# A change to a kernel

A Trainium2 kernel in Tile for eight cores. Each change is traced through the code before it is run; then its result is given, and at the end why.

## The inputs

From the reference program:

~~~python
kernel_name = 'mk_macaron_d1_jaxref_r8_b2c473'
_drawn_inputs = setup_float32
def setup_float32(seed: int=0):
    np.random.seed(seed)
    _w = jnp.asarray
    def _L0_attn_setup():
        import jax, jax.numpy as jnp
        import numpy as np
        HIDDEN = 512
        HEAD_DIM = 128
        N_Q_HEADS = 32
        N_KV_HEADS = 8
        SLIDING_WINDOW = 128
        ROPE_THETA = 10000.0
        BATCH, SEQ = (1, 256)
        def _rope(t, pos):
            d = t.shape[-1]
            half = d // 2
            inv_freq = ROPE_THETA ** (-jnp.arange(half, dtype=jnp.float32) / half)
            ang = pos[:, None].astype(jnp.float32) * inv_freq[None, :]
            cos = jnp.cos(ang)[None, :, None, :]
            sin = jnp.sin(ang)[None, :, None, :]
            t1, t2 = (t[..., :half], t[..., half:])
            return jnp.concatenate([t1 * cos - t2 * sin, t1 * sin + t2 * cos], axis=-1)
        key = jax.random.key(0)
        ks = jax.random.split(key, 5)
        w_scale = HIDDEN ** (-0.5)
        return {'x': jax.random.normal(ks[0], (BATCH, SEQ, HIDDEN), jnp.float32), 'wq': jax.random.normal(ks[1], (HIDDEN, N_Q_HEADS * HEAD_DIM), jnp.float32) * w_scale, 'wk': jax.random.normal(ks[2], (HIDDEN, N_KV_HEADS * HEAD_DIM), jnp.float32) * w_scale, 'wv': jax.random.normal(ks[3], (HIDDEN, N_KV_HEADS * HEAD_DIM), jnp.float32) * w_scale, 'wo': jax.random.normal(ks[4], (N_Q_HEADS * HEAD_DIM, HIDDEN), jnp.float32) * w_scale}
    _L0_attn_in = _L0_attn_setup()
    def _L0_ffn_setup():
        import jax, jax.numpy as jnp
        import numpy as np
        B, S, D, O, E, R = (2, 512, 512, 512, 8, 16)
        TOP_K = 2
        SCALING = 32.0 / 16.0
        key = jax.random.key(0)
        k = jax.random.split(key, 6)
        x = jax.random.normal(k[0], (B, S, D), dtype=jnp.float32)
        W_base = jax.random.normal(k[1], (O, D), dtype=jnp.float32) * 0.02
        b_base = jax.random.normal(k[2], (O,), dtype=jnp.float32) * 0.02
        W_router = jax.random.normal(k[3], (E, D), dtype=jnp.float32) * 0.01
        lora_A = jax.random.normal(k[4], (E, R, D), dtype=jnp.float32) * (1.0 / np.sqrt(D))
        lora_B = jax.random.normal(k[5], (E, O, R), dtype=jnp.float32) * 0.02
        return {'x': x, 'W_base': W_base, 'b_base': b_base, 'W_router': W_router, 'lora_A': lora_A, 'lora_B': lora_B}
    _L0_ffn_in = _L0_ffn_setup()
    _d = {'L0_attn_x': _L0_attn_in['x'], 'L0_attn_wq': _L0_attn_in['wq'], 'L0_attn_wk': _L0_attn_in['wk'], 'L0_attn_wv': _L0_attn_in['wv'], 'L0_attn_wo': _L0_attn_in['wo'], 'L0_ffn_W_base': _L0_ffn_in['W_base'], 'L0_ffn_b_base': _L0_ffn_in['b_base'], 'L0_ffn_W_router': _L0_ffn_in['W_router'], 'L0_ffn_lora_A': _L0_ffn_in['lora_A'], 'L0_ffn_lora_B': _L0_ffn_in['lora_B']}
    _x0 = _d['L0_attn_x']
    _d['L0_attn_x'] = jax.random.normal(jax.random.fold_in(jax.random.key(0), 1), (4, 256, 512), dtype=_x0.dtype)
    del _x0
    return _d
def setup_float32(seed=0):
    import zlib
    import numpy as np
    out = dict(_drawn_inputs(seed))
    spreads = {}
    factors = {}
    for name, (base, spread) in spreads.items():
        noise = np.random.default_rng([zlib.crc32(name.encode()), seed]).standard_normal(out[name].shape)
        drawn = base * np.exp(spread * noise) if base else spread * noise
        out[name] = jnp.asarray(drawn.astype(out[name].dtype))
    for name, factor in factors.items():
        out[name] = (out[name] * factor).astype(out[name].dtype)
    return out
def setup_inputs():
    return {k: jnp.asarray(v).astype(jnp.bfloat16) for k, v in setup_float32(0).items()}
~~~

## The kernel

This version passes the check below.

~~~python
import numpy as np
from concourse import bass, mybir
from concourse.masks import make_identity
from concourse.libnrt import (
    PhysicalAddress,
    get_dma_mask_from_physical,
    logical_to_physical_core_id,
)
F32 = mybir.dt.float32
BF16 = mybir.dt.bfloat16
U32 = mybir.dt.uint32
U16 = mybir.dt.uint16
ALU = mybir.AluOpType
ACTF = mybir.ActivationFunctionType
AX = mybir.AxisListType
POOL = mybir.EngineType.Pool
D = 512
NH = 16
NG = 4
EPS = 1e-5
NEG = -1.0e30
def input_shard_spec():
    b = ("core_a", "core_b")
    return {
        "L0_attn_x": (b, None, None),
        "L0_attn_wq": (None, "hbm"),
        "L0_attn_wk": (None, "hbm"),
        "L0_attn_wv": (None, "hbm"),
        "L0_attn_wo": ("hbm", None),
    }
def _bf16(a):
    import ml_dtypes
    return np.ascontiguousarray(a).astype(ml_dtypes.bfloat16)
def _tables():
    half = 64
    inv = 10000.0 ** (-np.arange(half, dtype=np.float64) / half)
    ang = np.arange(256, dtype=np.float64)[None, :] * inv[:, None]
    cos = np.concatenate([np.cos(ang), np.cos(ang)], 0)
    sin = np.concatenate([np.sin(ang), -np.sin(ang)], 0)
    sm = 128 ** -0.5
    i = np.arange(128)
    low = i[None, :] <= i[:, None]
    rope = np.concatenate([cos, sin, cos * sm, sin * sm], 1)
    masks = np.concatenate([np.ones((128, 128)), low.T.astype(np.float64), np.where(low, 0.0, NEG)], 1)
    return _bf16(np.concatenate([rope, masks], 1)), (~low).astype(np.uint16)
def _phys(arm, rank):
    base = arm.logical - arm.logical % 8
    return logical_to_physical_core_id(base + rank, arm.node_id_4, trn_type="TRN2")
def _route(arm, src, dst):
    ps, pd = _phys(arm, src), _phys(arm, dst)
    return PhysicalAddress.from_phys(pd), get_dma_mask_from_physical(ps, pd)
def kernel(tc, ins, outs):
    from contextlib import ExitStack
    nc = tc.nc
    x_d = ins["L0_attn_x"]
    wq_d, wk_d, wv_d, wo_d = (ins["L0_attn_" + n] for n in ("wq", "wk", "wv", "wo"))
    wb_d, bb_d, wr_d = ins["L0_ffn_W_base"], ins["L0_ffn_b_base"], ins["L0_ffn_W_router"]
    la_d, lb_d = ins["L0_ffn_lora_A"], ins["L0_ffn_lora_B"]
    out = outs[0]
    tabs, mask_u = _tables()
    tab_t = nc.inline_tensor(tabs, name="rope_and_masks")
    msk_t = nc.inline_tensor(mask_u, name="prev_mask")
    with ExitStack() as st:
        sb = st.enter_context(tc.sbuf_pool(name="sb", bufs=1))
        wk_ = st.enter_context(tc.sbuf_pool(name="work", bufs=2))
        ps = st.enter_context(tc.psum_pool(name="ps", bufs=1))
        def work(shape, dt, tag, bufs=None):
            kw = {} if bufs is None else {"bufs": bufs}
            return wk_.tile(shape, dt, tag=tag, name=tag, **kw)
        def psum(shape, tag, dt=F32):
            return ps.tile(shape, dt, tag=tag, name=tag, bufs={"q": 2, "s": 3, "t": 1, "o": 1, "y": 1}[tag])
        fin = [sb.tile([128, 3, D // 2], BF16, name=f"fin{i}") for i in range(4)]
        rcv = [sb.tile([128, D], BF16, name=f"rcv{t}") for t in range(2)]
        idn = sb.tile([128, 128], BF16, name="idn")
        hot = sb.tile([128, 256], BF16, name="hot")
        nc.vector.memset(hot[:], 0.5)
        make_identity(nc, idn[:])
        for f in fin:
            nc.vector.memset(f[:], 0.0)
        cc = st.enter_context(
            tc.collective(
                replica_groups=[list(range(8))],
                shared_outs=[*(f[:] for f in fin), rcv[0][:], rcv[1][:]],
                sems=6,
            )
        )
        x_sb = sb.tile([128, 2, D], BF16, name="x_sb")
        wb_sb = sb.tile([128, 4, D], BF16, name="wb_sb")
        la_sb = sb.tile([128, D], BF16, name="la_sb")
        wr_sb = sb.tile([8, D], BF16, name="wr_sb")
        bb_bc = sb.tile([128, D], BF16, name="bb_bc")
        lb_sb = sb.tile([128, 4, 8, 16], BF16, name="lb_sb")
        ctab = sb.tile([128, 4 * 256 + 3 * 128], BF16, name="ctab")
        msk = sb.tile([128, 128], U16, name="msk")
        wk_sb = sb.tile([128, 4, D], BF16, name="wk_sb")
        wv_sb = sb.tile([128, 4, D], BF16, name="wv_sb")
        wq_sb = sb.tile([128, 4, 2048], BF16, name="wq_sb")
        wo_sb = sb.tile([128, NH, D], BF16, name="wo_sb")
        def load_wq(q):
            nc.sync.dma_start(
                out=wq_sb[:, :, q * 512 : (q + 1) * 512],
                in_=wq_d[:, q * 512 : (q + 1) * 512].rearrange("(k p) n -> p k n", p=128),
            )
        def load_wo(q):
            nc.sync.dma_start(
                out=wo_sb[:, q * 4 : (q + 1) * 4, :],
                in_=wo_d[q * 512 : (q + 1) * 512, :].rearrange("(h p) n -> p h n", p=128),
            )
        nc.sync.dma_start(out=x_sb[:, 0, :], in_=x_d[0, 0:128, :])
        nc.sync.dma_start(out=la_sb[:], in_=la_d[:, :, :].rearrange("e r d -> (e r) d"))
        nc.sync.dma_start(out=wb_sb[:], in_=wb_d[:, :].rearrange("(c p) d -> p c d", p=128))
        nc.sync.dma_start(out=bb_bc[:], in_=bb_d[:].rearrange("(a o) -> a o", a=1).to_broadcast([128, D]))
        nc.sync.dma_start(out=x_sb[:, 1, :], in_=x_d[0, 128:256, :])
        for c in range(4):
            nc.sync.dma_start(out=lb_sb[:, c], in_=lb_d[:, c * 128 : (c + 1) * 128, :].rearrange("e p r -> p e r"))
        nc.sync.dma_start(out=wk_sb[:], in_=wk_d[:, :].rearrange("(k p) n -> p k n", p=128))
        nc.sync.dma_start(out=ctab[:], in_=tab_t[:, :])
        load_wq(0)
        nc.sync.dma_start(out=wv_sb[:], in_=wv_d[:, :].rearrange("(k p) n -> p k n", p=128))
        load_wq(1)
        load_wq(2)
        load_wo(0)
        nc.sync.dma_start(out=msk[:], in_=msk_t[:, :])
        load_wq(3)
        load_wo(1)
        load_wo(2)
        load_wo(3)
        def bcast(a, n):
            return a.rearrange("p (o s) -> p o s", o=1).to_broadcast([128, n, a.shape[-1]])
        def rope_tab(j, t):
            return ctab[:, j * 256 + t * 128 : j * 256 + (t + 1) * 128]
        ONELOW, ADDM = ctab[:, 1024:1280], ctab[:, 1280:1408]
        IDN = idn[:]
        nc.gpsimd.dma_start(out=wr_sb[:], in_=wr_d[:, :])
        nc.scalar.preload_act_table_set("natural_log_exp_and_others")
        iota = sb.tile([128, 8], F32, name="iota")
        nc.gpsimd.iota(iota[:], [[1, 8]], base=0, channel_multiplier=0, allow_small_or_imprecise_dtypes=True)
        iota_u = sb.tile([128, 8], U32, name="iota_u")
        nc.gpsimd.iota(iota_u[:], [[1, 8]], base=0, channel_multiplier=0)
        cb = sb.tile([128, 2], F32, name="cb")
        nc.vector.memset(cb[:, 0:1], EPS)
        nc.vector.memset(cb[:, 1:2], 1.0)
        wbT = sb.tile([128, 4, D], BF16, name="wbT")
        aT = sb.tile([128, 4, 136], BF16, name="aT")
        bT = sb.tile([128, D], BF16, name="bT")
        bh = sb.tile([128, D], F32, name="bh")
        na = sb.tile([128, 136], F32, name="na")
        aTc = sb.tile([128, 4, 136], BF16, name="aTc")
        ncw = sb.tile([128, D], F32, name="ncw")
        wbTc = sb.tile([128, 4, D], BF16, name="wbTc")
        def keep_warm(n, cols=256, bank="y"):
            pt = psum([128, 512], bank)
            for _ in range(n):
                nc.tensor.matmul(pt[:, 0:cols], hot[:, 0:128], hot[:, 0:cols], start=True, stop=True)
        def stats(src, tag):
            mv = moments(src, tag)
            return mv, rstd(mv, tag)
        def moments(src, tag):
            s6 = work([128, 6], F32, "s6" + tag)
            mv = work([128, 2], F32, "mv" + tag)
            nc.vector.bn_stats(s6[:], src)
            nc.vector.bn_aggr(mv[:], s6[:])
            return mv
        def rstd(mv, tag):
            rs = work([128, 1], F32, "rs" + tag)
            nc.scalar.activation(rs[:], mv[:, 1:2], ACTF.Ln, bias=cb[:, 0:1])
            nc.scalar.activation(rs[:], rs[:], ACTF.Exp, scale=-0.5)
            return rs
        def transpose_z(z, dst, banks, first=0):
            n = 4 // len(banks)
            for b, tag in enumerate(banks):
                pt = psum([128, n, 128], tag, BF16)
                for k in range(n):
                    c = (b * n + k) * 128
                    nc.tensor.transpose(pt[:, k, :], z[:, c : c + 128], IDN)
                (nc.vector.tensor_copy if b != first else nc.scalar.copy)(dst[:, b * n : (b + 1) * n], pt[:])
        class Ffn:
            def __init__(self, xin, xbias, xout, tag, banks, wa=aT, wb=wbT):
                self.wa, self.wb = wa, wb
                self.xin, self.xbias, self.xout, self.tag = xin, xbias, xout, tag
                self.bz, self.bh, self.bt, self.bb = banks
            def stat(self):
                self.moments()
                self.rstd()
            def moments(self):
                self.mv = moments(self.xin, self.tag)
            def rstd(self):
                self.rs = rstd(self.mv, self.tag)
            def center(self):
                self.z = work([128, D], BF16, "z", bufs=3)
                nc.vector.tensor_scalar(self.z[:], self.xin, self.mv[:, 0:1], None, ALU.subtract)
            def norm(self, first=0):
                self.zT = work([128, 4, 128], BF16, "zT")
                transpose_z(self.z, self.zT[:], self.bz, first)
            def turn(self, copy):
                self.zT = work([128, 4, 128], BF16, "zT")
                n = 4 // len(self.bz)
                for b, tag in enumerate(self.bz):
                    pt = psum([128, n, 128], tag, BF16)
                    for k in range(n):
                        c = (b * n + k) * 128
                        nc.tensor.transpose(pt[:, k, :], self.xin[:, c : c + 128], IDN)
                    copy(self.zT[:, b * n : (b + 1) * n], pt[:])
            def route(self):
                self.ph = ph = psum([128, 136], self.bh)
                for k in range(4):
                    nc.tensor.matmul(ph[:], self.zT[:, k, :], self.wa[:, k, :], start=k == 0, stop=k == 3)
            def top2(self):
                ph = self.ph
                lg = work([128, 8], F32, "lg")
                mx = work([128, 8], F32, "mx")
                mi = work([128, 8], U32, "mi")
                mf = work([128, 2], F32, "mf")
                dl = work([128, 1], F32, "dl")
                w1 = work([128, 1], F32, "w1")
                e2 = work([128, 8], F32, "e2")
                df = work([128, 8], F32, "df")
                we = work([128, 8], F32, "we")
                nc.vector.tensor_copy(lg[:], ph[:, 128:136])
                nc.vector.max(mx[:], lg[:])
                nc.vector.tensor_sub(dl[:], mx[:, 1:2], mx[:, 0:1])
                self.r = lg, mx, mi, mf, w1, e2, df, we
                self.dl = dl
            def soft(self, recip=False):
                w1 = self.r[4]
                nc.scalar.activation(w1[:], self.dl[:], ACTF.Exp, scale=self.rs[:])
                if not recip:
                    nc.scalar.activation(w1[:], w1[:], ACTF.Ln, bias=cb[:, 1:2])
                    nc.scalar.activation(w1[:], w1[:], ACTF.Exp, scale=-1.0)
            def gate(self, between=None):
                lg, mx, mi, mf, w1, e2, df, we = self.r
                nc.vector.max_index(mi[:], mx[:], lg[:])
                if between:
                    between()
                e12 = work([128, 2, 8], F32, "e12")
                nc.vector.tensor_tensor(
                    e12[:],
                    bcast(iota_u[:], 2),
                    mi[:, 0:2].rearrange("p (a o) -> p a o", o=1).to_broadcast([128, 2, 8]),
                    ALU.is_equal,
                )
                nc.vector.tensor_sub(df[:], e12[:, 0, :], e12[:, 1, :])
                self.r = *self.r[:5], e12[:, 1, :], df, we
            def index(self):
                lg, mx, mi = self.r[:3]
                nc.vector.max_index(mi[:], mx[:], lg[:])
            def gate_pool(self):
                lg, mx, mi, mf, w1, e2, df, we = self.r
                e1 = work([128, 8], F32, "e1")
                nc.gpsimd.tensor_copy(mf[:], mi[:, 0:2])
                nc.gpsimd.tensor_scalar(e2[:], iota[:], mf[:, 1:2], None, ALU.is_equal)
                nc.gpsimd.tensor_scalar(e1[:], iota[:], mf[:, 0:1], None, ALU.is_equal)
                nc.gpsimd.tensor_sub(df[:], e1[:], e2[:])
                self.r = *self.r[:5], e2[:], df, we
            def weigh(self, recip=False):
                lg, mx, mi, mf, w1, e2, df, we = self.r
                if recip:
                    nc.vector.tensor_scalar_add(w1[:], w1[:], 1.0)
                    nc.vector.reciprocal(w1[:], w1[:])
                nc.vector.scalar_tensor_tensor(we[:], df[:], w1[:], self.r[5], ALU.mult, ALU.add)
                self.scale_lora()
            def scale_lora(self):
                ph, we = self.ph, self.r[-1]
                self.hw = hw = work([128, 8, 16], BF16, "hw")
                nc.vector.tensor_mul(
                    hw[:],
                    ph[:, 0:128].rearrange("p (e r) -> p e r", e=8),
                    we[:].rearrange("p (e o) -> p e o", o=1).to_broadcast([128, 8, 16]),
                )
            def base(self, ks=range(4)):
                if 0 in ks:
                    self.pb = psum([128, D], self.bb)
                for k in ks:
                    nc.tensor.matmul(self.pb[:], self.zT[:, k, :], self.wb[:, k, :], start=k == 0, stop=False)
            def lora(self):
                self.lora_turn()
                self.lora_copy()
            def lora_turn(self):
                self.pt = psum([128, 128], self.bt, BF16)
                nc.tensor.transpose(self.pt[:], self.hw[:].rearrange("p e r -> p (e r)"), IDN)
            def lora_copy(self):
                self.hT = work([128, 128], BF16, "hT")
                nc.scalar.copy(self.hT[:], self.pt[:])
            def base_half(self, i):
                pb = psum([128, 256], "q")
                for k in range(4):
                    nc.tensor.matmul(pb[:], self.zT[:, k, :], self.wb[:, k, i * 256 : i * 256 + 256], start=k == 0, stop=False)
                return pb
            def finish_half(self, i, pb):
                cols = slice(i * 256, i * 256 + 256)
                nc.tensor.matmul(pb[:], self.hT[:], bT[:, cols], start=False, stop=True)
                nc.vector.scalar_tensor_tensor(x3h[i][:], pb[:], self.rs[:], self.xbias[:, cols], ALU.mult, ALU.add)
            def last_product(self):
                nc.tensor.matmul(self.pb[:], self.hT[:], bT[:], start=False, stop=True)
            def finish_pool(self, dst):
                t0 = work([128, 256], F32, "t0")
                nc.scalar.activation(t0[:], self.pb[:, 0:256], ACTF.Identity, scale=self.rs[:])
                nc.gpsimd.tensor_add(dst, t0[:], self.xbias[:, 0:256])
            def finish_dve(self, dst):
                nc.vector.scalar_tensor_tensor(dst, self.pb[:, 256:512], self.rs[:], self.xbias[:, 256:512], ALU.mult, ALU.add)
            def finish(self):
                nc.tensor.matmul(self.pb[:], self.hT[:], bT[:], start=False, stop=True)
                nc.vector.scalar_tensor_tensor(self.xout, self.pb[:], self.rs[:], self.xbias, ALU.mult, ALU.add)
        x1 = [sb.tile([128, D], F32, name=f"x1_{t}") for t in range(2)]
        x2 = [sb.tile([128, D], BF16, name=f"x2_{t}") for t in range(2)]
        x3_0 = sb.tile([128, D], BF16, name="x3_0")
        x3l = [x3_0[:, i * 256 : i * 256 + 256] for i in range(2)]
        xb = [sb.tile([128, D], F32, name=f"xb_{t}") for t in range(2)]
        xc = [sb.tile([128, D], F32, name=f"xc_{t}") for t in range(2)]
        z2T = [sb.tile([128, 4, 128], BF16, name=f"z2T_{t}") for t in range(2)]
        kr = [sb.tile([128, NG, 128], BF16, name=f"kr_{t}") for t in range(2)]
        v0 = sb.tile([128, D], BF16, name="v0")
        dv = sb.tile([128, D], BF16, name="dv")
        n2 = {}
        mv2 = {}
        def stat2(t):
            mv2[t] = moments(x1[t][:], "n")
        def rstd2(t):
            n2[t] = mv2[t], rstd(mv2[t], "n")
        z2 = {}
        def center2(t):
            mv, rs = n2[t]
            z2[t] = work([128, D], BF16, "z", bufs=3)
            nc.vector.tensor_scalar(z2[t][:], x1[t][:], mv[:, 0:1], rs[:], ALU.subtract, ALU.mult)
        def norm2(t, banks):
            transpose_z(z2[t], z2T[t][:], banks)
        class Rope:
            def __init__(self, t, dst, tab):
                self.cos, self.sin = bcast(rope_tab(tab, t), 4), bcast(rope_tab(tab + 1, t), 4)
                self.dst = dst
            def evac(self, pq):
                self.qb = work([128, 4, 128], BF16, "qb", bufs=3)
                nc.scalar.copy(self.qb[:], pq[:])
            def low(self, eng):
                self.rb = work([128, 4, 128], BF16, "rb", bufs=4)
                eng.tensor_mul(self.rb[0:64], self.qb[64:128], self.sin[64:128])
            def high(self, eng):
                eng.tensor_mul(self.rb[64:128], self.qb[0:64], self.sin[0:64])
            def cosine(self):
                self.ra = work([128, 4, 128], BF16, "ra", bufs=4)
                nc.vector.tensor_mul(self.ra[:], self.qb[:], self.cos)
            def add(self):
                nc.vector.tensor_add(self.dst, self.ra[:], self.rb[:])
        def project(pq, w, c0, t, heads):
            for hh in heads:
                c = c0 + hh * 128
                for k in range(4):
                    nc.tensor.matmul(pq[:, hh, :], w[:, k, c : c + 128], z2T[t][:, k, :], start=k == 0, stop=k == 3)
        rk = [Rope(t, kr[t][:], 2) for t in range(2)]
        def K(t, bank):
            pk = psum([128, 4, 128], bank)
            project(pk, wk_sb, 0, t, range(4))
            rk[t].evac(pk)
        def V(t, bank):
            pv = psum([128, D], bank)
            for k in range(4):
                nc.tensor.matmul(pv[:], z2T[t][:, k, :], wv_sb[:, k, :], start=k == 0, stop=k == 3)
            if t == 0:
                nc.scalar.copy(v0[:], pv[:])
            else:
                nc.vector.tensor_sub(dv[:], pv[:], v0[:])
        qr, pq, rq, pn, pT, oT, sc, nm, pe, ls = {}, {}, {}, {}, {}, {}, {}, {}, {}, {}
        def Q(u, half):
            t, g = divmod(u, 4)
            if half == 0:
                pq[u] = psum([128, 4, 128], "q")
            project(pq[u], wq_sb, g * 512, t, range(half * 2, half * 2 + 2))
            if half == 1:
                qr[u] = work([128, 4, 128], BF16, "qr", bufs=4)
                rq[u] = Rope(t, qr[u][:], 0)
                rq[u].evac(pq[u])
        def S(j):
            t, pr = divmod(j, 8)
            g = pr // 2
            u = j // 2
            q = qr[u]
            hs = (pr % 2) * 2
            if t == 0:
                s = psum([128, 2, 128], "s")
                nc.tensor.matmul(s[:], IDN, bcast(ADDM, 2), start=True, stop=False, skip_group_check=True)
                for hh in range(2):
                    nc.tensor.matmul(s[:, hh, :], q[:, hs + hh, :], kr[0][:, g, :], start=False, stop=True, skip_group_check=True)
                sc[j] = s[:]
            else:
                s = psum([128, 2, 256], "s")
                for hh in range(2):
                    for b in range(2):
                        nc.tensor.matmul(s[:, hh, b * 128 : (b + 1) * 128], q[:, hs + hh, :], kr[b][:, g, :], start=True, stop=True)
                sc[j] = s[:, :, 128:256]
                sc[j, 0] = s[:, :, 0:128]
        def M0(j):
            if j >= 8:
                nc.vector.copy_predicated(sc[j], bcast(msk[:], 2), sc[j, 0])
        def M1(j):
            nm[j] = work([128, 2], F32, "nm", bufs=4)
            nc.vector.tensor_reduce(nm[j][:], sc[j], AX.X, ALU.max, negate=True)
        def E(j):
            pe[j] = work([128, 2, 128], BF16, "p", bufs=4)
            ls[j] = work([128, 2], F32, "l", bufs=4)
            for hh in range(2):
                nc.scalar.activation(
                    pe[j][:, hh, :], sc[j][:, hh, :], ACTF.Exp, bias=nm[j][:, hh : hh + 1], accum_out=ls[j][:, hh : hh + 1]
                )
        def N(j):
            if j >= 16:
                return
            ri = work([128, 2], F32, "ri", bufs=4)
            nc.vector.reciprocal(ri[:], ls[j][:])
            pn[j] = work([128, 2, 128], BF16, "pn", bufs=4)
            nc.gpsimd.tensor_mul(pn[j][:], pe[j][:], ri[:].rearrange("p (a o) -> p a o", o=1).to_broadcast([128, 2, 128]))
        def T(j):
            t = j // 8
            pt = psum([128, 2, 128], "q" if j > 8 and j % 2 else "t", BF16)
            for hh in range(2):
                nc.tensor.transpose(pt[:, hh, :], pn[j][:, hh, :], IDN)
            pT[j] = work([128, t + 1, 2, 128], BF16, f"pT{t}", bufs=3)
            if t == 0:
                nc.vector.tensor_copy(pT[j][:, 0], pt[:])
            else:
                nc.vector.tensor_mul(
                    pT[j][:],
                    pt[:].rearrange("p (o h) s -> p o h s", o=1).to_broadcast([128, 2, 2, 128]),
                    ONELOW.rearrange("p (k o s) -> p k o s", k=2, o=1).to_broadcast([128, 2, 2, 128]),
                )
        po = {}
        def PV(j):
            t, pr = divmod(j, 8)
            g = pr // 2
            po[j] = psum([128, 2, 128], "q" if j > 8 and j % 2 else "o")
            nc.tensor.matmul(po[j][:], v0[:, g * 128 : (g + 1) * 128], pT[j][:, 0], start=True, stop=t == 0)
            if t:
                nc.tensor.matmul(po[j][:], dv[:, g * 128 : (g + 1) * 128], pT[j][:, 1], start=False, stop=True)
        def O(j):
            oT[j] = work([128, 2, 128], BF16, "oT", bufs=3)
            nc.scalar.copy(oT[j][:], po[j][:])
        y = {}
        def W(j):
            t, pr = divmod(j, 8)
            if pr == 0:
                y[t] = psum([128, D], "y")
            for hh in range(2):
                h = pr * 2 + hh
                nc.tensor.matmul(y[t][:], oT[j][:, hh, :], wo_sb[:, h, :], start=h == 0, stop=h == NH - 1)
        y_sb = [sb.tile([128, D], BF16, name=f"y_sb{t}") for t in range(2)]
        xy = [sb.tile([128, D], BF16, name=f"xy{t}") for t in range(2)]
        exch_inc = {}
        def send(t):
            nc.scalar.copy(y_sb[t][:], y[t][:])
            for arm in tc.SwitchCoreId([POOL]):
                rank = arm.logical % 8
                pa, mask = _route(arm, rank, rank ^ 1)
                cc.remote_dma(
                    rcv[t][:], y_sb[t][:], remote_sem=cc.sems[t],
                    pid=pa.pnc, routing_id=pa.rid, dma_engine_mask=mask,
                )
            exch_inc[t] = bin(mask).count("1")
        def keep(t):
            (nc.vector if t else nc.gpsimd).tensor_add(xy[t][:], x1[t][:], y_sb[t][:])
        def receive(t):
            cc.wait_inc(cc.sems[t], exch_inc[t], acquire=[rcv[t][:]])
            nc.vector.tensor_add(x2[t][:], xy[t][:], rcv[t][:])
        def with_bias(t):
            nc.gpsimd.tensor_add(xc[t][:], x1[t][:], bh[:])
        def with_own(t):
            nc.gpsimd.tensor_add(xc[t][:], xc[t][:], y_sb[t][:])
        def with_peer(t):
            nc.gpsimd.tensor_add(xc[t][:], xc[t][:], rcv[t][:])
        x3h = [sb.tile([128, 256], BF16, name=f"x3h{i}") for i in range(2)]
        cuts = [
            (src, slice(t * 128, t * 128 + 128), slice(i * 256, i * 256 + 256))
            for t in range(2)
            for i, src in enumerate([h[:] for h in x3h] if t else x3l)
        ]
        def give(*which):
            for arm in tc.SwitchCoreId([POOL]):
                rank = arm.logical % 8
                if rank >= 2:
                    pa, mask = _route(arm, rank, 0)
                    half = slice(rank % 2 * 64, rank % 2 * 64 + 64)
                    for i in which:
                        cc.remote_dma(
                            fin[i][half, rank // 2 - 1, :], cuts[i][0][half], remote_sem=cc.sems[2 + i],
                            pid=pa.pnc, routing_id=pa.rid, dma_engine_mask=mask,
                        )
            nc.scalar.dma_start(out=out[0, 0:128, :], in_=x3_0[:])
            for src, rows, cols in cuts[2:3]:
                nc.scalar.dma_start(out=out[0, rows, cols], in_=src)
        def take_all():
            for arm in tc.SwitchCoreId([POOL, mybir.EngineType.SP]):
                if arm.logical % 8 == 0:
                    total = sum(bin(_route(arm, r, 0)[1]).count("1") for r in range(2, 8))
                    for i, (src, rows, cols) in enumerate(cuts):
                        cc.wait_inc(cc.sems[2 + i], total, acquire=[fin[i][:]])
                        nc.sync.dma_start(out=out[1:4, rows, cols].rearrange("b p d -> p b d"), in_=fin[i][:])
                        if i == 1:
                            src, rows, cols = cuts[3]
                            nc.sync.dma_start(out=out[0, rows, cols], in_=src)
        st.enter_context(tc.manual_schedule())
        pool, dve = nc.gpsimd, nc.vector
        f1 = [
            Ffn(x_sb[:, 0, :], xb[0][:], x1[0][:], "a0", ("t", "s", "t", "q")),
            Ffn(x_sb[:, 1, :], xb[1][:], x1[1][:], "a1", ("o", "s", "o", "y")),
        ]
        f2 = [
            Ffn(x2[0][:], xc[0][:], None, "c0", ("s", "s", "s", "y"), aTc, wbTc),
            Ffn(x2[1][:], xc[1][:], None, "c1", ("st", "s", "o", "q"), aTc, wbTc),
        ]
        def wb_turn(k, copy):
            pw = psum([128, 4, 128], "s", BF16)
            for c in range(4):
                nc.tensor.transpose(pw[:, c, :], wb_sb[:, c, k * 128 : (k + 1) * 128], IDN)
            src = pw[:].rearrange("p a b -> p (a b)")
            if copy == "dve":
                nc.vector.tensor_scalar(wbT[:, k, :], src, 0.5, None, ALU.mult)
            else:
                nc.scalar.mul(wbT[:, k, :], src, 0.5)
        keep_warm(11)
        f1[0].stat()
        f1[0].center()
        pt = psum([128, 4, 136], "y", BF16)
        for k in range(4):
            nc.tensor.transpose(pt[:, k, 0:128], la_sb[:, k * 128 : (k + 1) * 128], IDN)
        for k in range(4):
            nc.tensor.transpose(pt[:, k, 128:136], wr_sb[:, k * 128 : (k + 1) * 128], IDN[0:8, 0:8])
        nc.scalar.copy(aT[:], pt[:])
        keep_warm(3, 128, "o")
        f1[0].norm(first=1)
        wb_turn(0, "act")
        wb_turn(1, "dve")
        f1[0].route()
        f1[0].top2()
        f1[0].soft(recip=True)
        f1[0].gate(lambda: wb_turn(2, "dve"))
        wb_turn(3, "act")
        f1[0].base(range(3))
        f1[0].weigh(recip=True)
        pool.tensor_scalar(bh[:], bb_bc[:], 0.5, None, ALU.mult)
        pool.tensor_add(xb[0][:], x_sb[:, 0, :], bh[:])
        pool.tensor_add(xb[1][:], x_sb[:, 1, :], bh[:])
        pt = psum([128, 4, 128], "o", BF16)
        for c in range(4):
            nc.tensor.transpose(pt[:, c, :], lb_sb[:, c].rearrange("p e r -> p (e r)"), IDN)
        f1[0].base(range(3, 4))
        f1[0].lora_turn()
        pca = psum([128, 136], "o")
        for k in range(4):
            nc.tensor.matmul(pca[:], hot[:, 0:128], aT[:, k, :], start=k == 0, stop=k == 3)
        pcw = psum([128, D], "q")
        def means(ks):
            for k in ks:
                nc.tensor.matmul(pcw[:], hot[:, 0:128], wbT[:, k, :], start=k == 0, stop=k == 3)
        means(range(1))
        nc.scalar.copy(bT[:], pt[:].rearrange("p a b -> p (a b)"))
        f1[0].lora_copy()
        nc.scalar.mul(na[:], pca[:], -2.0 / D)
        f1[1].stat()
        f1[1].center()
        f1[0].finish()
        means(range(1, 2))
        f1[1].norm()
        means(range(2, 4))
        nc.scalar.mul(ncw[:], pcw[:], -2.0 / D)
        pool.tensor_add(aTc[:], aT[:], bcast(na[:], 4))
        for k in range(4):
            pool.tensor_add(wbTc[:, k, :], wbT[:, k, :], ncw[:])
        f1[1].route()
        f1[1].base()
        stat2(0)
        rstd2(0)
        f1[1].top2()
        center2(0)
        f1[1].soft()
        f1[1].gate()
        norm2(0, "ts")
        f1[1].weigh()
        pk = psum([128, 4, 128], "s")
        project(pk, wk_sb, 0, 0, range(2))
        f1[1].lora_turn()
        f1[1].lora_copy()
        project(pk, wk_sb, 0, 0, range(2, 4))
        rk[0].evac(pk)
        f1[1].finish()
        table = {}
        def at(i, slot, *fs):
            table.setdefault((i, slot), []).extend(fs)
        def run(i, slot):
            for f in table.get((i, slot), ()):
                f()
        first, second = (-8, -6, -5, -3, -1, 1, 3, 5), (-7, -5, -4, -3, 0, 2, 4, 6)
        for u in range(8):
            hi, e = dve, 2 * u - (u >= 5)
            at(first[u], "q", lambda u=u: Q(u, 0))
            at(second[u], "q", lambda u=u: Q(u, 1))
            at(e - 6, "rope", lambda u=u: rq[u].low(pool), lambda u=u, hi=hi: rq[u].high(hi), lambda u=u: rq[u].cosine())
            at(e - 5 if u else -6, "rope", lambda u=u: rq[u].add())
            if u == 0:
                at(-6, "rope", lambda: stat2(1))
        at(-8, "rope", lambda: rk[0].low(pool), lambda: rk[0].high(dve), lambda: rk[0].cosine())
        at(-8, "rope", lambda: rk[0].add())
        at(-5, "x", lambda: V(0, "q"), lambda: rstd2(1))
        at(-4, "rope", lambda: center2(1))
        at(-3, "x", lambda: norm2(1, "t"))
        at(-1, "x", lambda: K(1, "y"))
        at(1, "rope", lambda: rk[1].low(dve), lambda: rk[1].high(dve), lambda: rk[1].cosine())
        at(2, "rope", lambda: rk[1].add())
        at(5, "x", lambda: V(1, "q"))
        at(-4, "x", lambda: with_bias(0), lambda: with_bias(1))
        at(13, "x", lambda: keep(0))
        at(14, "x", lambda: with_own(0), lambda: receive(0), lambda: f2[0].moments())
        at(16, "x", lambda: f2[0].rstd())
        def on(f, j):
            if 0 <= j < 16:
                f(j)
        for i in range(-8, 17):
            on(O, i - 1)
            on(E, i + 3)
            on(N, i + 2)
            on(S, i + 4)
            run(i, "q")
            on(M0, i + 4)
            if i < 4:
                on(M1, i + 4)
                run(i, "rope")
                on(T, i + 1)
            else:
                on(T, i + 1)
                on(M1, i + 4)
                run(i, "rope")
            if i < 8:
                on(W, i - 1)
                run(i, "x")
                on(PV, i)
            else:
                on(PV, i)
                on(W, i - 1)
                run(i, "x")
            run(i, "y")
            if i == 8:
                send(0)
        send(1)
        with_peer(0)
        f2[0].turn(nc.vector.tensor_copy)
        keep(1)
        f2[0].route()
        f2[0].top2()
        f2[0].index()
        f2[0].soft()
        f2[0].base()
        receive(1)
        f2[0].gate_pool()
        with_own(1)
        with_peer(1)
        f2[1].turn(nc.scalar.copy)
        f2[1].moments()
        f2[1].rstd()
        f2[0].weigh()
        f2[1].route()
        f2[0].lora_turn()
        f2[0].lora_copy()
        f2[1].top2()
        f2[1].soft(recip=True)
        f2[1].gate()
        pb = [f2[1].base_half(0)]
        f2[0].last_product()
        pb.append(f2[1].base_half(1))
        f2[0].finish_pool(x3l[0])
        keep_warm(4, 256, "t")
        f2[1].weigh(recip=True)
        f2[0].finish_dve(x3l[1])
        f2[1].lora()
        for i in range(2):
            f2[1].finish_half(i, pb[i])
        give(0, 1, 2, 3)
        take_all()
~~~

## The check

Each version is built for the chip and then run in the instruction-level simulator with its race detector on. The run must end, and the outputs must be finite and agree with the reference within bounds. A version can fail by a data race, a semaphore race, a deadlock, NaN or inf, wrong values, a read of memory that it has not written, or a refusal by the build. The simulator fills memory that was never written with NaN and refuses most reads of bytes that still belong to an earlier tile. Tile gives a tile its slot at its first write; tiles of one tag take their slots in the order in which the code first writes them, while other ready work may be reordered; a deadlock over slots is found when the kernel is built.

## Change 1, to the kernel above

~~~diff
--- before.py
+++ after.py
@@ -259,6 +259,18 @@
                     nc.vector.reciprocal(w1[:], w1[:])
                 nc.vector.scalar_tensor_tensor(we[:], df[:], w1[:], self.r[5], ALU.mult, ALU.add)
                 self.scale_lora()
+            def weigh_pair(self):
+                lg, mx, mi, mf, w1, e2, df, we = self.r
+                nc.gpsimd.tensor_scalar(w1[:], w1[:], 1.0, -1.0, ALU.add, ALU.pow)
+                ab = [work([128, 8, 16], F32, n) for n in ("hb", "ha")]
+                for t, m in zip(ab, (e2, df[:])):
+                    nc.vector.tensor_mul(
+                        t[:],
+                        self.ph[:, 0:128].rearrange("p (e r) -> p e r", e=8),
+                        m.rearrange("p (e o) -> p e o", o=1).to_broadcast([128, 8, 16]),
+                    )
+                self.hw = hw = work([128, 8, 16], BF16, "hw")
+                nc.vector.scalar_tensor_tensor(hw[:], ab[1][:], w1[:], ab[0][:], ALU.mult, ALU.add)
             def scale_lora(self):
                 ph, we = self.ph, self.r[-1]
                 self.hw = hw = work([128, 8, 16], BF16, "hw")
@@ -660,12 +672,12 @@
         f2[1].top2()
         f2[1].soft(recip=True)
         f2[1].gate()
+        f2[1].weigh_pair()
         pb = [f2[1].base_half(0)]
         f2[0].last_product()
         pb.append(f2[1].base_half(1))
         f2[0].finish_pool(x3l[0])
         keep_warm(4, 256, "t")
-        f2[1].weigh(recip=True)
         f2[0].finish_dve(x3l[1])
         f2[1].lora()
         for i in range(2):
~~~

### Trace

1. The diff, hunk by hunk.
 - Hunk 1 adds `weigh_pair` to `Ffn`. It touches `w1` [128,1] F32 in place on Pool, two new tags `hb` and `ha` ([128,8,16] F32, pool `work`, 2 bufs), reads `self.ph` (PSUM), `e2` and `df`, and writes a tile of tag `hw` (BF16).
 - Hunk 2 calls `f2[1].weigh_pair()` straight after `f2[1].gate()` and drops `f2[1].weigh(recip=True)` after `keep_warm(4, 256, "t")`. No semaphore, PSUM tag or index changes.

2. Unpacking of `self.r`. `top2` sets `self.r = lg, mx, mi, mf, w1, e2, df, we`. `f2[1].gate()` then sets `self.r = *self.r[:5], e12[:, 1, :], df, we`, which is 5 + 3 = 8 entries, so the eight-name unpack fits. In `weigh_pair` `e2` is therefore an access pattern of shape [128,8], and `df` is still a tile. The loop uses `(e2, df[:])`, so both are access patterns and both take `m.rearrange("p (e o) -> p e o", o=1)`. The `e2` tile from `top2` is not the one read; the bytes read are those of `e12`, written by the `is_equal` in `gate`. `df` is written by `nc.vector.tensor_sub(df[:], e12[:, 0, :], e12[:, 1, :])` before it. Both are written before the first read.

3. The arithmetic. `soft(recip=True)` leaves w1 = exp(dl·rs) and skips the Ln/Exp pair. The old path made w1 = 1/(1+w1), we = df·w1 + e2, hw = ph·we. The new path has `tensor_scalar(w1[:], w1[:], 1.0, -1.0, ALU.add, ALU.pow)`, which is (w1 + 1)^-1. Are the two products swapped? `zip(ab, (e2, df[:]))` gives ab[0] (`hb`) = ph·e2 and ab[1] (`ha`) = ph·df. The final line is `ab[1]*w1 + ab[0]` = ph·(df·w1 + e2). The pairing is right. The intermediates are F32, so only the last rounding to BF16 is left, as before. The base lies in (1, 2], since dl ≤ 0 and rs > 0, so the power cannot give inf or NaN.

4. Legality of the Pool instruction. `w1` is a tile of `wk_`, an SBUF pool, so the rule that GpSimd cannot access PSUM is kept. Both scalars are immediates and the dtype is F32. Is `ALU.pow` an operation Pool takes? The Trainium skill does not say which ALU operations Pool accepts. The printed kernel uses no `pow` elsewhere, so this stays a small open risk of a refusal.

5. Legality of the DVE instructions. Each `tensor_mul` has one PSUM input (`self.ph[:, 0:128]`) and one SBUF input (`m`). The Trainium skill's PSUM page states that a VectorE instruction may take at most one tensor input from PSUM; that holds here. Output [128,8,16], `ph` viewed as [128,8,16], and `m` broadcast to [128,8,16] agree. The last `scalar_tensor_tensor` takes `ab[1]` and `ab[0]`, both SBUF and both starting at partition 0, with `w1` as a [128,1] F32 pointer scalar in SBUF, also at partition 0. The start quadrants are equal, so the hang of differing quadrants does not arise. The BF16 output is in SBUF, so PSUM's 4-byte write rule is not in play.

6. Order on `w1`. Writers and readers: ACT writes it in `soft` (`Exp` with `scale=self.rs[:]`), Pool reads and rewrites it, DVE reads it as scalar. All three are ordinary accesses to one tile, and Tile tracks RAW and WAW on them and makes the waits. The final DVE instruction also reads `ab` written by DVE just before; that is a same-engine read-after-write that the VectorE page says DRAIN does not protect, but Tile's dependency tracking covers it with a wait. No hand semaphore takes part. Closed.

7. Slots in `work`. Tags `hb` and `ha` are each first written once in the whole kernel, because `weigh_pair` is called once; 2 bufs suffice. Tag `hw` has tiles from f1[0], f1[1], f2[0], f2[1]. The fourth reuses the second slot (f1[1]'s), whose only reader is `f1[1].lora_turn()`, long issued. The f2[0] tile keeps the other slot. The write order is unchanged: `f2[0].weigh()` precedes `f2[1].weigh_pair()`. The `we` tile of f2[1] now is never written. Does it hold a slot? A slot is given at first write, so it takes none, and no code reads it.

8. Space. Growth is 2 tags × 2 bufs × 512 B = 2048 B per partition. The largest residents are `wq_sb` and `wo_sb` at 16384 B each, then `fin` at 6144 B, and several of about 4096 B; the sum stays well below the limit, so growth is small against it.

9. PSUM slots. `self.ph` of f2[1] is on tag `s` (3 bufs), and its last reader is now the second `tensor_mul`, earlier than the old `scale_lora`. An earlier release cannot block a later claimant. After `f2[1].route()` no code claims tag `s` again: `lora_turn` takes `o`, `base_half` takes `q` twice, `keep_warm` takes `t`. Could PE write the bank while DVE reads it? Each live tile has its own bank, and no later matmul goes to `s`. Closed.

10. A cycle between the queues. Under `manual_schedule` take each queue in code order.
 - DVE: `gate`, two products, final product (waits for Pool's `w1`), then `finish_dve` of f2[0], then `finish_half`.
 - Pool: `gate_pool` of f2[0], `with_own(1)`, `with_peer(1)`, the new `tensor_scalar`, then the add of `finish_pool`.
 - ACT: the copies of `f2[1].turn`, its `rstd`, `lora_copy` of f2[0], `Exp` of `soft`, the `Identity` of `finish_pool`, `lora_copy` of f2[1].
 - PE: `route`, `lora_turn` of f2[0], two `base_half` around `last_product`, the warm matmuls, `lora_turn` of f2[1].
 The Pool instruction waits only for ACT's `Exp`, which needs `dl` from DVE's `top2` and `rs`; both lie before `weigh_pair` on their queues. `with_peer(1)` waits for `rcv[1]`, which `receive(1)` already acquired earlier in the code. `last_product` needs f2[0]'s `hT`, made before. Nothing on Pool or ACT ahead of `w1` needs the new DVE product, so no cycle closes.

11. The removed call. The dropped `weigh(recip=True)` held the `+1`, the `reciprocal`, the `we` product and `scale_lora`. All its results are replaced: `w1` by Pool, `self.hw` by the last line of `weigh_pair`. `f2[1].lora()` reads `self.hw[:].rearrange("p e r -> p (e r)")` later, and `self.hw` is set under that name with the same shape and dtype. `finish_half` reads `self.hT`, `self.rs` and `self.xbias`; none of them came from `weigh`. The exchange in `give` and the waits in `take_all` are not touched.

12. Weighing. The riskiest new access is DVE's use of `w1` after Pool rewrites it in place; it is closed by Tile's tracking of that tile, with Pool's own input made earlier by `soft`. Values, shapes, slots and queues hold. What remains is whether the builder takes `ALU.pow` on Pool, which the printed lines do not settle against. The forecast is a pass.

Verdict before the run: it passes the check (chance of passing: 87 in 100).

### Result

The version was refused by the build.

~~~text
AssertionError: tensor_scalar on nc.gpsimd: op0=add and op1=pow must each be one of bypass, add, subtract, mult, max, min, is_equal, is_gt, is_ge, is_le, is_lt, the Pool engine's TENSOR_SCALAR op set (neuron-cc: NCC_IXCG966 "Instruction engine check failed (Pool)"; a bit-vector op pair is a Vector-engine-only form there, NCC_IBIR766). not_equal and the bit-vector ops run on nc.vector.tensor_scalar; divide, pow, mod and abs_max on neither engine's tensor_scalar
~~~

## Trying a fix

The message refuses a `tensor_scalar` on `nc.gpsimd` with op0=add and op1=pow: pow is outside the Pool set it lists, and it adds that pow runs on neither engine's `tensor_scalar`. Step 4 left this open as a risk. The line is the first instruction of `weigh_pair`, the only printed use of `ALU.pow`. Moving it to `nc.vector` would be refused as well. A repair has to supply 1/(1 + w1) before the final `scalar_tensor_tensor` by accepted instructions. Pool can keep the add, with the second operation left out as in the `bh` line. The inverse can come from `nc.vector.reciprocal`, which `weigh` already uses on `w1`. Placed after the loop, it leaves both products independent of `w1`, as the change intended.

~~~diff
--- before.py
+++ after.py
@@ -262,5 +262,5 @@
             def weigh_pair(self):
                 lg, mx, mi, mf, w1, e2, df, we = self.r
-                nc.gpsimd.tensor_scalar(w1[:], w1[:], 1.0, -1.0, ALU.add, ALU.pow)
+                nc.gpsimd.tensor_scalar(w1[:], w1[:], 1.0, None, ALU.add)
                 ab = [work([128, 8, 16], F32, n) for n in ("hb", "ha")]
                 for t, m in zip(ab, (e2, df[:])):
@@ -271,4 +271,5 @@
                     )
                 self.hw = hw = work([128, 8, 16], BF16, "hw")
+                nc.vector.reciprocal(w1[:], w1[:])
                 nc.vector.scalar_tensor_tensor(hw[:], ab[1][:], w1[:], ab[0][:], ALU.mult, ALU.add)
             def scale_lora(self):
~~~

Add is in Pool's listed set, and `reciprocal` on the Vector engine already passes in `weigh`, so the refusal should go. The value is again 1/(1 + w1). Tile orders ACT's `Exp`, Pool's add, the reciprocal and the last read on the one tile. No tile, tag or byte is added. The remaining risk is a second fault hidden by the refusal, such as SBUF space for `hb` and `ha`, 2048 bytes per partition; it looks small. Chance of passing: 91 in 100.

The patched version passed the check.

The run confirms that the build accepts Pool's add and the Vector engine's `reciprocal`, and that order, space and values pass together; no run took either edit alone, and the patched version was not run on a chip. The patch cures the fault for the check, where alone it exists. It gives up one part of the change: the inverse goes back to the Vector engine. The printed code shows no other place to mend.

## Why change 1 failed

The rule that decides comes from the build: each operation of a `tensor_scalar`, fused or alone, must be one that the issuing engine's `tensor_scalar` takes, whatever the operands' shapes, memories and order. Before the change these lines were protected because `weigh` made the sum with `tensor_scalar_add` and the inverse with `reciprocal`, as two Vector instructions, and asked no engine for a power.

On a chip. The build refuses this version, so no program exists and nothing reaches a chip.

The trace in hindsight. Step 4 went wrong. It raised the deciding question, "Is `ALU.pow` an operation Pool takes?", noted that the kernel uses `pow` nowhere else, and then left it as "a small open risk". Step 12 turned that gap into a pass, saying the printed lines "do not settle against" it. What remained was the assumption that an operation with a name in `ALU` is accepted by Pool's `tensor_scalar`.

The printed code pointed the other way. Every Pool `tensor_scalar` in the kernel uses only `ALU.is_equal` or `ALU.mult`; every inverse is made by `nc.vector.reciprocal` or by ScalarE's Ln and Exp, and never by a power. The new Pool line was the one instruction in the diff whose operation had no precedent in the kernel, and it deserved the heaviest weight.

Step 9 also holds a false statement, though it decides nothing. It says that after `f2[1].route()` no code claims tag `s` again and that `lora_turn` takes `o`. That is true of `f2[1]` only: `f2[0]` has the banks `("s", "s", "s", "y")`, so `f2[0].lora_turn()`, which comes after `f2[1].route()`, claims `s`. The claim is harmless, because tag `s` has three slots and the tiles of `f2[0]` that came before have had their last readers earlier in the code, so it does not need the slot of `f2[1]`'s `ph`. Step 3's algebra was right and holds for the patched version too, which forms the same 1/(1 + w1) in two instructions.

To carry over. When a change adds a `tensor_scalar`, gives it another operation or moves it to another engine, check each of its operations against the set that engine accepts; the message here says that neither Pool's nor the Vector engine's `tensor_scalar` takes `pow` or `divide`. An operation that appears nowhere else in a passing kernel is an open question to weigh heavily, not a minor one.
